# Causal masking of the row maximum moved from mask matmuls on the tensor engine into masked max reductions on the vector engine

A Trainium2 kernel in raw Bass, reviewed for correctness before it was run.

## The reference

~~~python
import numpy as np
import jax
import jax.numpy as jnp
def _softmax(x, axis=-1):
    return jax.nn.softmax(x, axis=axis)
def _gelu(x):
    return jax.nn.gelu(x, approximate=True)
def _silu(x):
    return jax.nn.silu(x)
def _sigmoid(x):
    return jax.nn.sigmoid(x)
def _layernorm(x, axis=-1, eps=1e-05):
    m = jnp.mean(x, axis=axis, keepdims=True)
    v = jnp.var(x, axis=axis, keepdims=True)
    return (x - m) / jnp.sqrt(v + eps)
def _scatter_add(tgt, idx, src, axis=0):
    return tgt.at[idx].add(src)
def _segment_sum(src, seg, n):
    return jax.ops.segment_sum(src, seg, n)
kernel_name = 'mk_seq_preln_d1_jaxref_r8_dc0886'
def setup_inputs(seed: int=0):
    np.random.seed(seed)
    _w = jnp.asarray
    def _L0_attn_setup():
        import jax, jax.numpy as jnp
        import numpy as np
        B, L, D = (2, 256, 128)
        H, HD = (16, 64)
        LD = 32
        key = jax.random.key(seed)
        ks = jax.random.split(key, 6)
        s = lambda fan_in: 1.0 / np.sqrt(fan_in)
        x_bld = jax.random.normal(ks[0], (B, L, D), dtype=jnp.float32)
        Wq = jax.random.normal(ks[1], (D, H, HD), dtype=jnp.float32) * s(D)
        Wkv_down = jax.random.normal(ks[2], (D, LD), dtype=jnp.float32) * s(D)
        Wk_up = jax.random.normal(ks[3], (LD, H, HD), dtype=jnp.float32) * s(LD)
        Wv_up = jax.random.normal(ks[4], (LD, H, HD), dtype=jnp.float32) * s(LD)
        Wout = jax.random.normal(ks[5], (H, HD, D), dtype=jnp.float32) * s(H * HD)
        return {'x_bld': x_bld, 'Wq': Wq, 'Wkv_down': Wkv_down, 'Wk_up': Wk_up, 'Wv_up': Wv_up, 'Wout': Wout}
    _L0_attn_in = _L0_attn_setup()
    def _L0_ffn_setup():
        import jax, jax.numpy as jnp
        import numpy as np
        TEMPERATURE = 0.5
        CAPACITY_FACTOR = 1.25
        TOP_K = 1
        key = jax.random.key(seed)
        ks = jax.random.split(key, 5)
        B, S, D, H, E = (4, 256, 128, 256, 8)
        s = 0.02
        return {'x': jax.random.normal(ks[0], (B, S, D), jnp.float32), 'gate_w': jax.random.normal(ks[1], (E, D), jnp.float32) * s, 'gate_b': jnp.zeros((E,), jnp.float32), 'rms_w': jnp.ones((E,), jnp.float32), 'w1': jax.random.normal(ks[2], (E, D, H), jnp.float32) * s, 'b1': jnp.zeros((E, H), jnp.float32), 'w2': jax.random.normal(ks[3], (E, H, D), jnp.float32) * s, 'b2': jnp.zeros((E, D), jnp.float32)}
    _L0_ffn_in = _L0_ffn_setup()
    _d = {'L0_attn_x_bld': _L0_attn_in['x_bld'], 'L0_attn_Wq': _L0_attn_in['Wq'], 'L0_attn_Wkv_down': _L0_attn_in['Wkv_down'], 'L0_attn_Wk_up': _L0_attn_in['Wk_up'], 'L0_attn_Wv_up': _L0_attn_in['Wv_up'], 'L0_attn_Wout': _L0_attn_in['Wout'], 'L0_ffn_gate_w': _L0_ffn_in['gate_w'], 'L0_ffn_gate_b': _L0_ffn_in['gate_b'], 'L0_ffn_rms_w': _L0_ffn_in['rms_w'], 'L0_ffn_w1': _L0_ffn_in['w1'], 'L0_ffn_b1': _L0_ffn_in['b1'], 'L0_ffn_w2': _L0_ffn_in['w2'], 'L0_ffn_b2': _L0_ffn_in['b2']}
    _x0 = _d['L0_attn_x_bld']
    _d['L0_attn_x_bld'] = jax.random.normal(jax.random.fold_in(jax.random.key(seed), 1), (32, 256, 128), dtype=_x0.dtype)
    del _x0
    return _d
def reference(L0_attn_x_bld, L0_attn_Wq, L0_attn_Wkv_down, L0_attn_Wk_up, L0_attn_Wv_up, L0_attn_Wout, L0_ffn_gate_w, L0_ffn_gate_b, L0_ffn_rms_w, L0_ffn_w1, L0_ffn_b1, L0_ffn_w2, L0_ffn_b2):
    def _L0_attn_ref(x_bld, Wq, Wkv_down, Wk_up, Wv_up, Wout):
        import jax, jax.numpy as jnp
        import numpy as np
        B, L, D = (2, 256, 128)
        H, HD = (16, 64)
        LD = 32
        q_blhd = jnp.einsum('bld,dhk->blhk', x_bld, Wq)
        latent_bll = jnp.einsum('bld,dc->blc', x_bld, Wkv_down)
        k_blhd = jnp.einsum('blc,chk->blhk', latent_bll, Wk_up)
        v_blhd = jnp.einsum('blc,chk->blhk', latent_bll, Wv_up)
        attn = jnp.einsum('bqhd,bkhd->bhqk', q_blhd, k_blhd) / jnp.sqrt(jnp.asarray(HD, dtype=x_bld.dtype))
        l = x_bld.shape[1]
        mask = (jnp.arange(l)[None, :] <= jnp.arange(l)[:, None])[None, None]
        neg_inf = jnp.finfo(attn.dtype).min
        attn = jax.nn.softmax(jnp.where(mask, attn, neg_inf), axis=-1)
        y_blhd = jnp.einsum('bhqk,bkhd->bqhd', attn, v_blhd)
        return jnp.einsum('bqhd,hdo->bqo', y_blhd, Wout)
    def _L0_ffn_ref(x, gate_w, gate_b, rms_w, w1, b1, w2, b2):
        import jax, jax.numpy as jnp
        import numpy as np
        TEMPERATURE = 0.5
        CAPACITY_FACTOR = 1.25
        TOP_K = 1
        B, S, D = x.shape
        E = gate_w.shape[0]
        xf = x.reshape(-1, D)
        N = xf.shape[0]
        logits = xf @ gate_w.T + gate_b
        eps = jnp.finfo(logits.dtype).eps
        ms = jnp.mean(logits * logits, axis=-1, keepdims=True)
        logits = logits * jax.lax.rsqrt(ms + eps) * rms_w
        gates = jax.nn.softmax(logits / TEMPERATURE, axis=-1)
        g, idx = jax.lax.top_k(gates, TOP_K)
        g, idx = (g[:, 0], idx[:, 0])
        capacity = min(int(np.ceil(N * TOP_K / E * CAPACITY_FACTOR)), N)
        counts = jnp.zeros((E,), jnp.int32).at[idx].add(1)
        active = (counts > 0) & (capacity >= 1)
        mask = active[idx].astype(gates.dtype)
        masked = g * mask
        norm_g = masked / (masked + 1e-06)
        h = jax.nn.gelu(jnp.einsum('nd,edh->neh', xf, w1) + b1, approximate=False)
        y = jnp.einsum('neh,ehd->ned', h, w2) + b2
        out = (y * norm_g[:, None, None]).sum(axis=1)
        return out.reshape(B, S, D)
    x = L0_attn_x_bld
    x = x + _L0_attn_ref(_layernorm(x, axis=-1), L0_attn_Wq, L0_attn_Wkv_down, L0_attn_Wk_up, L0_attn_Wv_up, L0_attn_Wout)
    x = x + _L0_ffn_ref(_layernorm(x, axis=-1), L0_ffn_gate_w, L0_ffn_gate_b, L0_ffn_rms_w, L0_ffn_w1, L0_ffn_b1, L0_ffn_w2, L0_ffn_b2)
    return x
_drawn_inputs = setup_inputs
def setup_inputs(seed=0):
    import zlib
    import numpy as np
    out = dict(_drawn_inputs(seed))
    spreads = {'L0_ffn_gate_b': (0.0, 0.1),
     'L0_ffn_rms_w': (1.0, 0.2),
     'L0_ffn_b1': (0.0, 0.1),
     'L0_ffn_b2': (0.0, 0.1)}
    factors = {}
    for name, (base, spread) in spreads.items():
        noise = np.random.default_rng([zlib.crc32(name.encode()), seed]).standard_normal(out[name].shape)
        drawn = base * np.exp(spread * noise) if base else spread * noise
        out[name] = jnp.asarray(drawn.astype(out[name].dtype))
    for name, factor in factors.items():
        out[name] = (out[name] * factor).astype(out[name].dtype)
    return out
~~~

## The kernel before

This version passed the check below.

Parts that the change does not touch are left out, as marked.

~~~python
import concourse.bass as bass
from concourse import mybir
from contextlib import ExitStack
def preln_block(nc, x, Wq, Wkv, Wk_up, Wv_up, Wout, gate_w, gate_b, rms_w, w1, b1, w2, b2, out):
    F32, F32R, BF16 = mybir.dt.float32, mybir.dt.float32r, mybir.dt.bfloat16
    ALU, ACT, AX = mybir.AluOpType, mybir.ActivationFunctionType, mybir.AxisListType
    B, L, D = x.shape
    _, H, HD = Wq.shape
    C = Wkv.shape[1]
    E, _, FH = w1.shape
    P = 128
    G = P // C
    NG = H // G
    QT = L // P
    NT = B * QT
    NBUF = 3
    PR = 6
    HC = E * FH // P
    CH = 512
    CT = CH // P
    NC = NT // CT
    SQ = NT // 4
    FIRST = SQ // 4
    EPS = 1e-5
    MASKED = -1.0e30
    KS = 3 * C
    PG = G * L + G * P
    assert QT == 2 and D == P and B % NBUF == 2
    x_tiles = x.rearrange("b (s p) d -> p (b s) d", p=P)
    out_tiles = out.rearrange("b (s p) d -> p (b s) d", p=P)
    keep = ExitStack()
    with keep:
        def sem(name):
            return keep.enter_context(nc.semaphore(name))
        def sb(name, shape, dt=F32):
            return keep.enter_context(nc.sbuf_tensor(name, shape, dt))
        X = sb("X", [P, NT, D])
        stats = sb("stats", [P, NT, 6])
        mv = sb("mv", [P, NT, 2])
        std = sb("std", [P, NT])
        rstd = sb("rstd", [P, NT])
        ident = sb("ident", [P, P])
        w1_raw = sb("w1_raw", [P, E, FH])
        w2_raw = sb("w2_raw", [P, HC, D])
        banks = [keep.enter_context(nc.psum_tensor(f"bank{i}", [P, 512], F32)) for i in range(2)]
        SA = keep.enter_context(nc.psum_tensor("scores_q", [P, 3, 512], F32))
        SB_ = keep.enter_context(nc.psum_tensor("scores_k", [P, 3, 512], F32))
        Qs = [sb(f"Qstack{i}", [P, H, L], F32R) for i in range(NBUF)]
        Ls = [sb(f"Lstack{i}", [P, L], F32R) for i in range(NBUF)]
        Ln = [sb(f"latent{i}", [P, QT, C], F32) for i in range(NBUF)]
        Pr = [sb(f"probs{i}", [P, PG + G * P], F32) for i in range(PR)]
        xn = sb("xn", [P, QT, D], F32)
        xnT = sb("xnT", [P, L], F32)
        q_hi = sb("q_hi", [P, NG, L], F32R)
        q_lo = sb("q_lo", [P, NG, L], F32R)
        nmax = sb("nmax", [P, H, QT], F32)
        m_hi = sb("m_hi", [H * QT, P], F32R)
        m_lo = sb("m_lo", [H * QT, P], F32R)
        O = sb("O", [P, NG, L], F32)
        On = sb("On", [P, NG, L], F32)
        rden = sb("rden", [P, L], F32)
        rdb = sb("rdb", [P, NG, L], F32)
        wq_sb = Pr[0][:, 0:H * HD]
        wk_sb = Pr[1][0:C, 0:H * HD]
        wv_sb = Pr[2][0:C, 0:H * HD]
        wo_sb = Pr[3][:, 0:H * HD].rearrange("p (g o) -> p g o", o=D)
        wqT = Pr[4][:, 0:H * HD].rearrange("p (g d) -> p g d", d=D)
        wkT = Pr[5][:, 0:H * C].rearrange("p (g s c) -> p g s c", s=2, c=C)
        wvT = Pr[5][:, H * C:H * C + H // 2 * C].rearrange("p (g c) -> p g c", c=C)
        wlat = sb("wlat", [P, 3, C], F32)
        A = sb("A", [P, H, C], F32)
        Wvo = sb("Wvo", [P, NG, D], F32)
        ident_b = sb("ident_b", [P, P], BF16)
        mask = sb("mask", [P, G, P], BF16)
        one_t = sb("one_t", [P, NG, C], F32)
        neg_half = sb("neg_half", [P, SQ], F32)
        x_in = [sem(f"x_in{i}") for i in range(5)]
        wq_in, wk_in, wo_in, lat_in, ffn_in = sem("wq_in"), sem("wk_in"), sem("wo_in"), sem("lat_in"), sem("ffn_in")
        consts, zeroed = sem("consts"), sem("zeroed")
        masks_set, ones_set, selects_begun, shuffles_begun = sem("masks_set"), sem("ones_set"), sem("selects_begun"), sem("shuffles_begun")
        k_zeroed, wT_ready, wT_copied, v_copied = sem("k_zeroed"), sem("wT_ready"), sem("wT_copied"), sem("v_copied")
        A_ready, A_copied, vo_ready, vo_copied = sem("A_ready"), sem("A_copied"), sem("vo_ready"), sem("vo_copied")
        var_ready, rstd_done = sem("var_ready"), sem("rstd_done")
        stats_done, aggr_done = sem("stats_done"), sem("aggr_done")
        xn_ready, xT_ready, xT_copied = sem("xn_ready"), sem("xT_ready"), sem("xT_copied")
        lat_ready, lat_hi_done, lat_lo_done = sem("lat_ready"), sem("lat_hi_done"), sem("lat_lo_done")
        q_ready, q_hi_done, q_lo_done = sem("q_ready"), sem("q_hi_done"), sem("q_lo_done")
        q_stacked = [sem(f"q_stacked{i}") for i in range(NBUF)]
        m_stacked = [sem(f"m_stacked{i}") for i in range(NBUF)]
        scores_ready, max_done = sem("scores_ready"), sem("max_done")
        mT_ready, mhi_done, m_done = sem("mT_ready"), sem("mhi_done"), sem("m_done")
        scoresT_ready, exp_done, masked, summed = sem("scoresT_ready"), sem("exp_done"), sem("masked"), sem("summed")
# ... lines 93 to 110 left out
        NH, RU, LAG = 4, 4, 2
# ... lines 112 to 165 left out
        def chunks(eng, step):
            for c in range(2):
                step(c, 0, c, True)
            with eng.Fori(1, NC // 2 - 1) as r:
                for u in range(2):
                    step(2 * r + u, r, u, True)
            for c in range(NC - 2, NC):
                step(c, c // 2, c % 2, c + 1 < NC)
        def after(c, k):
            return not isinstance(c, int) or c >= k
        with nc.Block() as block:
            @block.sync
            def _(sp):
# ... lines 179 to 199 left out
                def stack_m(b, r, u):
                    sp.wait_ge(m_done, b + 1)
                    for k, src in enumerate((m_hi, m_lo)):
                        sp.dma_start(Qs[u][KS + k:KS + k + 1, :, :].rearrange("o h (s q) -> o (h s) q", q=P).bitcast(F32),
                                     src[:, :].bitcast(F32)).then_inc(m_stacked[u], 16)
                stack_q(0, 0, 0)
                stack_q(1, 0, 1)
                stack_m(0, 0, 0)
                def step(i, r, u, ahead):
                    if ahead >= 2:
                        stack_q(i + 2, *turn(r, u, 2))
                    if ahead:
                        stack_m(i + 1, *turn(r, u, 1))
                batches(sp, step)
                def chunk_step(c, r, u, more):
                    sp.wait_ge(y_done, c + 1)
                    sp.dma_start(out_tiles[:, bass.ds(c * CT, CT), :], y[u][:, :, :]).then_inc(stored[u], 16)
                chunks(sp, chunk_step)
                for u in range(2):
                    sp.wait_ge(stored[u], 16 * (NC // 2))
            @block.gpsimd
            def _(pool):
                pool.memset(ident[:, :], 0.0).then_inc(zeroed, 1)
                pool.memset(mask[:, :, :], 0.0).then_inc(zeroed, 1)
                pool.memset(one_t[:, :, :], 1.0).then_inc(zeroed, 1)
                pool.memset(neg_half[:, :], -0.5).then_inc(zeroed, 1)
                pool.memset(ones[:, :], 1.0).then_inc(zeroed, 1)
                pool.memset(euler[:, :], 2.718281828459045).then_inc(zeroed, 1)
                pool.wait_ge(zeroed, 6)
                pool.affine_select(out=ident[:, :], in_=ident[:, :], compare_op=ALU.not_equal, fill=1.0, base=0,
                                   pattern=[[-1, P]], channel_multiplier=1).then_inc(consts, 1)
                def root(first, n, ready):
                    pool.wait_ge(var_ready, ready)
                    pool.tensor_tensor(rstd[:, first:first + n], std[:, first:first + n], neg_half[:, 0:n],
                                       ALU.pow).then_inc(rstd_done, 1)
                root(0, FIRST, 1)
                pool.affine_select(out=mask[:, :, :], in_=mask[:, :, :], compare_op=ALU.is_ge, fill=MASKED, base=0,
                                   pattern=[[0, G], [-1, P]], channel_multiplier=1).then_inc(consts, 1)
                W = C // NG
                pool.affine_select(out=one_t[:, :, :], in_=one_t[:, :, :], compare_op=ALU.is_ge, fill=0.0, base=0,
                                   pattern=[[-W, NG], [1, C]], channel_multiplier=0).then_inc(masks_set, 1)
                pool.wait_ge(masks_set, 1)
                pool.affine_select(out=one_t[:, :, :], in_=one_t[:, :, :], compare_op=ALU.is_ge, fill=0.0, base=W - 1,
                                   pattern=[[W, NG], [-1, C]], channel_multiplier=0).then_inc(consts, 1)
                pool.wait_ge(consts, 3)
                pool.tensor_copy(ident_b[:, :], ident[:, :]).then_inc(consts, 1)
                root(FIRST, SQ - FIRST, 2)
                def mask_probs(b, t, u):
                    pool.wait_ge(exp_done, NG * b + t + 1)
                    pool.sem_inc(selects_begun, 1)
                    blocks = Pr[(NG * u + t) % PR][:, :].rearrange("p (n q) -> p n q", q=P)
                    for part in (blocks[:, 0:2 * G:2, :], blocks[:, 2 * G:3 * G, :]):
                        ins = pool.affine_select(out=part, in_=part, compare_op=ALU.is_ge, fill=0.0, base=0,
                                                 pattern=[[0, G], [1, P]], channel_multiplier=-1)
                    ins.then_inc(masked, 1)
                def sum_probs(b, t, u):
                    blocks = Pr[(NG * u + t) % PR][:, :].rearrange("p (n q) -> p n q", q=P)
                    pool.wait_ge(masked, NG * b + t + 1)
                    pool.tensor_tensor(blocks[:, 3 * G:4 * G, :], blocks[:, 1:2 * G:2, :], blocks[:, 2 * G:3 * G, :],
                                       ALU.add).then_inc(summed, 1)
                def divide(b):
                    pool.wait_ge(o_copied, NG * b + NG)
                    pool.wait_ge(rdb_done, b + 1)
# ... lines 263 to 298 left out
            def _(act):
# ... lines 300 to 323 left out
                def high_latents(b, u):
                    act.wait_ge(lat_ready, b + 1)
                    act.activation(Ls[u][0:KS, :], banks[0][0:KS, 0:L], ACT.Copy)
                    act.activation(Ln[u][:, :, :].rearrange("p s c -> p (s c)"), banks[0][:, L:L + QT * C],
                                   ACT.Copy).then_inc(lat_hi_done, 1)
                def high_queries(b, before):
# ... lines 330 to 340 left out
                def exps(b, t, u):
# ... lines 342 to 344 left out
                    if t < 2 and later(b, 2):
                        act.wait_ge(d_ready, b - 1)
                    bank = score_banks(b, t)
                    act.activation(Pr[(NG * u + t) % PR][:, 0:PG], bank[:, :, :].rearrange("p a q -> p (a q)"), ACT.Exp).then_inc(exp_done, 1)
                copy_xT(0)
                high_latents(0, 0)
# ... lines 351 to 382 left out
                batches(act, step)
                def chunk_step(c, r, u, more):
                    for k in range(HC):
                        if more and k == 10:
                            high_x(c + 1, 1 - u)
                        act.wait_ge(up_ready, HC * c + k + 1)
                        if k >= NH or after(c, 1):
                            act.wait_ge(down_done, HC * c + k + 1 - NH)
                        act.activation(h_hi[k % NH][:, :], up_banks[k % RU], ACT.Gelu,
                                       bias=b1_col[:, k:k + 1]).then_inc(hhi_done, 1)
                        act.activation(hid[k % NH][:, :], up_banks[k % RU], ACT.Gelu,
                                       bias=b1_col[:, k:k + 1]).then_inc(hid_done, 1)
                chunks(act, chunk_step)
            @block.vector
            def _(dve):
                dve.memset(wkT, 0.0).then_inc(k_zeroed, 1)
                for u in range(NBUF):
                    ins = dve.memset(Ls[u][KS:P, :].bitcast(F32), 1.0)
                ins.then_inc(ones_set, 1)
                def token_stats(piece, load, first, n):
                    dve.wait_ge(x_in[load], 16)
                    for k in range(first, first + n):
                        ins = dve.bn_stats(stats[:, k, :], X[:, k, :])
                    ins.then_inc(stats_done, 1)
                    dve.wait_ge(stats_done, piece + 1)
                    for k in range(first, first + n):
                        ins = dve.bn_aggr(mv[:, k, :], stats[:, k, :])
                    ins.then_inc(aggr_done, 1)
                    dve.wait_ge(aggr_done, piece + 1)
                    dve.tensor_scalar(std[:, first:first + n], mv[:, first:first + n, 1], EPS, None,
                                      ALU.add).then_inc(var_ready, 1)
                def normalize(b):
                    if later(b, 1):
                        dve.wait_ge(xT_ready, b)
                    for s in range(QT):
                        n = bass.ds(b * QT + s, 1)
                        ins = dve.tensor_scalar(xn[:, s, :], X[:, n, :].rearrange("p o d -> p (o d)"),
                                                mv[:, n, 0:1].rearrange("p o d -> p (o d)"), rstd[:, n],
                                                ALU.subtract, ALU.mult)
                    ins.then_inc(xn_ready, 1)
                def low_latents(b, u):
                    dve.wait_ge(lat_hi_done, b + 1)
                    dve.tensor_tensor(Ls[u][2 * C:KS, :], banks[0][2 * C:KS, 0:L], Ls[u][2 * C:KS, :].bitcast(F32),
                                      ALU.subtract).then_inc(lat_lo_done, 1)
                def low_queries(b):
                    for k in range(2):
                        dve.wait_ge(q_hi_done, 2 * b + k + 1)
                        dve.tensor_tensor(q_lo[:, 2 * k:2 * k + 2, :].rearrange("p t q -> p (t q)"), banks[1 - k][:, :],
                                          q_hi[:, 2 * k:2 * k + 2, :].rearrange("p t q -> p (t q)").bitcast(F32),
                                          ALU.subtract).then_inc(q_lo_done, 1)
                def maxima(b, t):
                    bank = query_banks(b, t)
                    dve.wait_ge(scores_ready, NG * b + t + 1)
                    if t == 0 and later(b, 1):
                        dve.wait_ge(mT_ready, b)
                    dve.tensor_reduce(nmax[:, G * t:G * t + G, 0], bank[:, 0, :].rearrange("p (j k) -> p j k", k=P),
                                      axis=AX.X, op=ALU.max, negate=True)
                    dve.tensor_reduce(nmax[:, G * t:G * t + G, 1], bank[:, 1:3, :].rearrange("p a (j k) -> p (a j) k", k=L),
                                      axis=AX.X, op=ALU.max, negate=True).then_inc(max_done, 1)
                def split_max(b, r, u):
                    dve.wait_ge(mT_ready, b + 1)
                    if later(b, 1):
                        rr, uu = turn(r, u, -1)
                        dve.wait_ge(m_stacked[uu], 32 * (rr + 1))
                    dve.tensor_copy(m_hi[:, :], banks[1][0:H * QT, 0:P]).then_inc(mhi_done, 1)
                    dve.wait_ge(mhi_done, b + 1)
                    dve.tensor_tensor(m_lo[:, :], banks[1][0:H * QT, 0:P], m_hi[:, :].bitcast(F32), ALU.subtract).then_inc(m_done, 1)
                def invert_sums(b):
                    dve.wait_ge(d_ready, b + 1)
                    if later(b, 1):
                        dve.wait_ge(rdb_done, b)
                    dve.reciprocal(rden[:, :], banks[0][:, 0:L]).then_inc(rden_done, 1)
                def spread_sums(b):
                    dve.wait_ge(rden_done, b + 1)
                    if later(b, 1):
                        dve.wait_ge(on_done, b)
# ... lines 459 to 462 left out
                def residual(b):
                    dve.wait_ge(out_ready, b + 1)
                    xb = X[:, bass.ds(b * QT, QT), :]
                    dve.tensor_tensor(xb, banks[0][:, 0:L].rearrange("p (s d) -> p s d", d=D), xb, ALU.add).then_inc(x1_done, 1)
                def chunk_stats(c, u):
                    for k in range(CT):
# ... lines 469 to 476 left out
                    dve.wait_ge(fv, 6 * c + 1)
                    dve.tensor_scalar(var_eps[:, :], mv2[u][:, :, 1], EPS, None, ALU.add).then_inc(var_done, 1)
                def normalize_chunk(c, u):
                    dve.wait_ge(rstd2_done, c + 1)
# ... lines 481 to 490 left out
                def gate_in(c):
                    dve.wait_ge(lg_ready, c + 1)
                    parts = bank_x(c)[:, 0:CT * 2 * E].rearrange("p (j a e) -> p j a e", a=2, e=E)
                    dve.tensor_tensor(lg2[:, :, :], parts[:, :, 0, :], gate_bc[:, 0:1, :].to_broadcast([P, CT, E]),
                                      ALU.add).then_inc(bias_added, 1)
                    dve.wait_ge(bias_added, c + 1)
                    dve.tensor_tensor(lg[:, :, :], lg2[:, :, :], parts[:, :, 1, :], ALU.add).then_inc(fv, 1)
                    dve.wait_ge(fv, 6 * c + 2)
                    dve.tensor_tensor(lg2[:, :, :], lg[:, :, :], lg[:, :, :], ALU.mult).then_inc(fv, 1)
                    dve.wait_ge(fv, 6 * c + 3)
                    dve.tensor_reduce(g[:, :], lg2[:, :, :], axis=AX.X, op=ALU.add).then_inc(fv, 1)
                    dve.wait_ge(fv, 6 * c + 4)
                    dve.tensor_scalar(ms[:, :], g[:, :], 1.0 / E, 1.1920928955078125e-07, ALU.mult, ALU.add).then_inc(ms_done, 1)
                def gate_max(c):
                    dve.wait_ge(rms_done, c + 1)
# ... lines 506 to 508 left out
                    dve.wait_ge(fv, 6 * c + 6)
                    dve.tensor_reduce(zmax[:, :], lg[:, :, :], axis=AX.X, op=ALU.max).then_inc(gate_step, 1)
                    dve.wait_ge(gate_step, 5 * c + 1)
                    dve.tensor_tensor(z[:, :, :], lg[:, :, :], zmax[:, :].unsqueeze(2).to_broadcast([P, CT, E]), ALU.subtract).then_inc(z_done, 1)
                def gate_out(c, u):
                    dve.wait_ge(ez_done, c + 1)
                    dve.tensor_reduce(ms[:, :], ez[:, :, :], axis=AX.X, op=ALU.add).then_inc(gate_step, 1)
                    dve.wait_ge(gate_step, 5 * c + 2)
                    dve.reciprocal(g[:, :], ms[:, :]).then_inc(gate_step, 1)
                    dve.wait_ge(gate_step, 5 * c + 3)
                    dve.tensor_scalar(zmax[:, :], g[:, :], 1e-06, None, ALU.add).then_inc(gate_step, 1)
                    dve.wait_ge(gate_step, 5 * c + 4)
                    dve.reciprocal(ms[:, :], zmax[:, :]).then_inc(gate_step, 1)
# ... lines 522 to 527 left out
                def add_bias(c, u):
                    dve.wait_ge(down_done, HC * c + HC)
                    if after(c, 1):
                        dve.wait_ge(yT_turned, c)
                    dve.tensor_scalar(yT[:, :], sum_banks[u][:, :], b2_col[:, :], None, ALU.add).then_inc(yT_done, 1)
                def finish(c, r, u):
                    dve.wait_ge(yT_turned, c + 1)
# ... lines 535 to 537 left out
                    for k in range(CT):
                        n = bass.ds(c * CT + k, 1)
                        ins = dve.scalar_tensor_tensor(y[u][:, k, :], bank_y[:, k * D:k * D + D], norm[u][:, k:k + 1],
                                                       X[:, n, :].rearrange("p o d -> p (o d)"), ALU.mult, ALU.add)
                    ins.then_inc(y_done, 1)
                def low_weights(k):
# ... lines 544 to 549 left out
                    dve.wait_ge(gwh_done, 1)
                    dve.tensor_tensor(gw_parts[:, 1, :], banks[0][:, HC:HC + E], gw_parts[:, 0, :].bitcast(F32), ALU.subtract)
                    dve.tensor_copy(gate_bc[:, 0, :], banks[0][:, HC + E:HC + 2 * E])
                    dve.tensor_scalar(gate_bc[:, 1, :], banks[0][:, HC + 2 * E:HC + 3 * E], 2.0, None, ALU.mult)
                    dve.tensor_copy(b1_col[:, :], banks[0][:, 0:HC])
                    dve.tensor_copy(b2_col[:, :], banks[0][:, D:D + 1]).then_inc(small_done, 1)
                token_stats(0, 0, 0, FIRST)
                dve.wait_ge(rstd_done, 1)
                normalize(0)
                normalize(1)
                low_latents(0, 0)
                token_stats(1, 1, FIRST, SQ - FIRST)
                low_queries(0)
                low_latents(1, 1)
                low_queries(1)
                dve.wait_ge(rstd_done, 2)
                normalize(2)
                for t in range(NG):
                    maxima(0, t)
                split_max(0, 0, 0)
                def step(i, r, u, ahead):
                    if later(i, 1):
                        invert_sums(i - 1)
                    for t in range(NG):
                        if ahead:
                            maxima(i + 1, t)
                        if t == 0 and later(i, 1):
                            spread_sums(i - 1)
                        if isinstance(i, int) and i < 3:
                            token_stats(2 + 4 * i + t, i + 2, SQ * (i + 1) + SQ // 4 * t, SQ // 4)
                        if t == 0 and ahead >= 2:
                            low_latents(i + 2, (u + 2) % NBUF)
                        if t == 1 and ahead >= 2:
                            low_queries(i + 2)
                        if t == 1 and ahead == 1:
# ... lines 585 to 633 left out
            def _(pe):
                pe.wait_ge(consts, 1)
                pe.wait_ge(wq_in, 16)
                for g in range(H // 2):
                    pe.transpose(SB_[:, g // 4, g % 4 * D:g % 4 * D + D], wq_sb[:, g * P:g * P + P], ident[:, :])
                pe.wait_ge(wk_in, 32)
                for v, w in enumerate((wk_sb, wv_sb)):
                    for g in range(H // 2):
                        at = (v * H // 2 + g) * C
                        ins = pe.transpose(SB_[:, 2, at:at + C], w[:, g * P:g * P + P], ident[0:C, 0:C])
                ins.then_inc(wT_ready, 1)
                def weights_A():
                    pe.wait_ge(wT_copied, 3)
                    for g in range(H // 2):
                        ins = pe.matmul(SA[:, 0, g * 2 * C:g * 2 * C + 2 * C], wqT[:, g, :],
                                        wkT[:, g, :, :].rearrange("p s c -> p (s c)"), start=True, stop=True)
                    ins.then_inc(A_ready, 1)
                def weights_vo():
                    pe.wait_ge(wo_in, 16)
                    pe.wait_ge(v_copied, 1)
                    for h in range(H):
                        g, s, t, j = h // 2, h % 2, h // G, h % G
                        rows = slice(HD * s, HD * s + HD)
                        ins = pe.matmul(SB_[C * j:C * j + C, s, t * D:t * D + D], wvT[rows, g, :], wo_sb[rows, g, :],
                                        start=True, stop=True)
                    ins.then_inc(vo_ready, 1)
                def transpose_x(b):
                    pe.wait_ge(xn_ready, b + 1)
                    for s in range(QT):
                        ins = pe.transpose(banks[0][:, s * P:s * P + P], xn[:, s, :], ident[:, :])
                    ins.then_inc(xT_ready, 1)
                def latents(b):
                    pe.wait_ge(xT_copied, b + 1)
                    pe.matmul(banks[0][0:KS, 0:L], wlat[:, :, :].rearrange("p k c -> p (k c)"), xnT[:, :], start=True, stop=True)
                    for s in range(QT):
                        ins = pe.matmul(banks[0][:, L + s * C:L + s * C + C], xnT[:, s * P:s * P + P], wlat[:, 0, :],
                                        start=True, stop=True)
                    ins.then_inc(lat_ready, 1)
                def queries(b, k):
                    for t in range(2 * k, 2 * k + 2):
                        ins = pe.matmul(banks[1 - k][:, t % 2 * L:t % 2 * L + L],
                                        A[:, G * t:G * t + G, :].rearrange("p h c -> p (h c)"), xnT[:, :], start=True, stop=True)
                    ins.then_inc(q_ready, 1)
                def scores(b, t, u):
                    bank = query_banks(b, t)
                    pe.matmul(bank[:, 0, :], ident_b[:, :], mask[:, :, :].rearrange("p j k -> p (j k)"), start=True, stop=False,
                              skip_group_check=True)
                    for a_ in range(2):
                        pe.matmul(bank[:, 1 + a_, :].rearrange("p (j k) -> p j k", k=L)[:, :, P:L], ident_b[:, :],
                                  mask[:, 0:2, :], start=True, stop=False, skip_group_check=True)
                    for j in range(G):
                        h = G * t + j
                        pe.matmul(bank[:, 0, j * P:j * P + P], Qs[u][0:KS, h, 0:P], Ls[u][0:KS, 0:P],
                                  start=False, stop=True, skip_group_check=True)
                        ins = pe.matmul(bank[:, 1 + j // 2, j % 2 * L:j % 2 * L + L], Qs[u][0:KS, h, P:L], Ls[u][0:KS, :],
                                        start=False, stop=True, skip_group_check=True)
                    ins.then_inc(scores_ready, 1)
                def scores_T(b, t, u):
                    K = KS + 2
                    bank = score_banks(b, t)
                    for a_ in range(2):
                        h = G * t + 2 * a_
                        pe.matmul(bank[:, a_, :], Ls[u][0:K, 0:P], Qs[u][0:K, h:h + 2, :].rearrange("p h q -> p (h q)"),
                                  start=True, stop=True)
                    pe.matmul(bank[:, 2, :], Ls[u][0:K, P:L], Qs[u][0:K, G * t:G * t + G, P:L],
                              start=True, stop=True).then_inc(scoresT_ready, 1)
                def parts(u, t):
                    p = Pr[(4 * u + t) % PR]
                    for j in range(G):
                        yield 0, j, p[:, j * L:j * L + L], slice(0, L)
                    for j in range(G):
                        yield 1, j, p[:, G * L + j * P:G * L + j * P + P], slice(P, L)
                def weigh(b, t, u, bank):
                    pe.wait_ge(masked, NG * b + t + 1)
                    for s, j, p, q in parts(u, t):
                        ins = pe.matmul(bank[C * j:C * j + C, q], Ln[u][:, s, :], p, start=(s == 0), stop=(s == 1),
                                        skip_group_check=True)
                    ins.then_inc(o_ready, 1)
                def sums(b, u, bank, ts):
                    for t in ts:
                        pe.wait_ge(summed, NG * b + t + 1)
                        blocks = Pr[(NG * u + t) % PR][:, :].rearrange("p (n q) -> p n q", q=P)
                        for j in range(G):
                            last = 3 * G + j
                            ins = pe.matmul(bank[C * j:C * j + C, 0:L], one_t[:, t, :], blocks[:, 2 * j:last + 1:last - 2 * j, :],
                                            start=(t == 0), stop=(t == NG - 1), skip_group_check=True)
                    if ts[-1] == NG - 1:
                        ins.then_inc(d_ready, 1)
                def project(b, bank):
                    pe.wait_ge(on_done, b + 1)
                    for s in range(QT):
                        for t in range(NG):
                            ins = pe.matmul(bank[:, s * D:s * D + D], On[:, t, s * P:s * P + P], Wvo[:, t, :],
                                            start=(t == 0), stop=(t == NG - 1))
                    ins.then_inc(out_ready, 1)
                def transpose_max():
                    pe.transpose(banks[1][0:H * QT, 0:P], nmax[:, :, :].rearrange("p h s -> p (h s)"),
                                 ident[:, :]).then_inc(mT_ready, 1)
                def transpose_chunk(c):
                    pe.wait_ge(xn2_done, c + 1)
                    if after(c, 1):
                        pe.wait_ge(ms_done, c)
                    for k in range(CT):
                        ins = pe.transpose(bank_x(c)[:, k * P:k * P + P], xn2[:, k, :], ident[:, :])
                    ins.then_inc(xT2_ready, 1)
                def logits(c, u):
                    pe.wait_ge(xlo_done, c + 1)
                    for k in range(CT):
                        tok = slice(k * P, k * P + P)
                        at = k * 2 * E
                        pe.matmul(bank_x(c)[:, at:at + 2 * E], x_hi[u][:, tok], gw_parts[:, :, :].rearrange("p a e -> p (a e)"),
                                  start=True, stop=False, skip_group_check=True)
                        ins = pe.matmul(bank_x(c)[:, at:at + E], x_lo[u][:, tok], gw_parts[:, 0, :], start=False, stop=True,
                                        skip_group_check=True)
                    ins.then_inc(lg_ready, 1)
                def up(c, k, u):
# ... lines 750 to 762 left out
                def turn_y(c):
# ... lines 764 to 766 left out
                    for j in range(CT):
                        ins = pe.transpose(bank_y[:, j * D:j * D + D], yT[:, j * P:j * P + P], ident[:, :])
                    ins.then_inc(yT_turned, 1)
                def turn_small():
                    pe.wait_ge(gw_in, 48)
                    pe.wait_ge(b2_in, 16)
                    pe.wait_ge(b1_in, 16)
                    pe.transpose(banks[0][:, 0:HC], b1_rows[:, :], ident[0:HC, 0:HC])
                    pe.transpose(banks[0][:, HC:HC + E], gw[:, :], ident[0:E, 0:E])
                    pe.matmul(banks[0][:, HC + E:HC + 3 * E], ones[0:1, :], gate_rows[:, :, :].rearrange("o a e -> o (a e)"), start=True, stop=True)
                    pe.matmul(banks[0][:, D:D + 1], b2_rows[:, :], ones[:, 0:1], start=True, stop=True).then_inc(small_ready, 1)
                transpose_x(0)
                pe.wait_ge(lat_in, 48)
                latents(0)
                weights_A()
                pe.wait_ge(A_copied, 1)
                queries(0, 0)
                pe.wait_ge(lat_lo_done, 1)
                queries(0, 1)
                weights_vo()
                pe.wait_ge(q_lo_done, 2)
                transpose_x(1)
                latents(1)
                queries(1, 0)
                pe.wait_ge(lat_lo_done, 2)
                queries(1, 1)
                pe.wait_ge(consts, 4)
                pe.wait_ge(ones_set, 1)
                pe.wait_ge(vo_copied, 1)
                pe.wait_ge(q_stacked[0], 16 * 3 * G)
                for t in range(NG):
                    if t >= 2:
                        pe.wait_ge(max_done, t - 1)
                    scores(0, t, 0)
                pe.wait_ge(max_done, NG)
                pe.wait_ge(q_lo_done, 4)
                transpose_max()
                def step(i, r, u, ahead):
                    r1, u1 = turn(r, u, 1)
                    for t in range(NG):
                        if ahead:
                            if t == 0:
                                pe.wait_ge(q_stacked[u1], 16 * 3 * G * (r1 + 1))
                            pe.wait_ge(max_done, NG * (i + 1) + t)
                            scores(i + 1, t, u1)
                        if t == 0:
# ... lines 813 to 861 left out
                    if ahead:
                        pe.wait_ge(max_done, NG * (i + 2))
                        transpose_max()
                    sums(i, u, banks[0], range(2, NG))
# ... lines 866 to 899 left out
_INS = ["L0_attn_x_bld", "L0_attn_Wq", "L0_attn_Wkv_down", "L0_attn_Wk_up", "L0_attn_Wv_up", "L0_attn_Wout", "L0_ffn_gate_w",
        "L0_ffn_gate_b", "L0_ffn_rms_w", "L0_ffn_w1", "L0_ffn_b1", "L0_ffn_w2", "L0_ffn_b2"]
def kernel(**inputs):
# ... lines 903 to 905 left out
    from concourse.bass_utils import run_bass_kernel_spmd as _run
    nc = _bacc.Bacc("TRN2", target_bir_lowering=False, num_devices=1)
    arrays, args = {}, []
    for name in _INS:
        a = _np.ascontiguousarray(inputs[name])
        arrays[f"in_{name}"] = a
        args.append(nc.dram_tensor(f"in_{name}", a.shape, _mybir.dt.from_np(a.dtype), kind="ExternalInput").ap())
    shape = inputs["L0_attn_x_bld"].shape
    args.append(nc.dram_tensor("out_0", shape, _mybir.dt.float32, kind="ExternalOutput").ap())
# ... lines 915 to 918 left out
~~~

## The change

The kernel needs each query row's causal maximum before the exponentials. Earlier, bf16 identity matmuls added the mask to PSUM ahead of the score matmuls. The new version writes plain scores to PSUM and lets `tensor_tensor_reduce` add one shared fp32 mask and take the maximum in a single vector instruction per head and query tile, which saves three matmuls per group. The stored maximum is now positive, so the constant rows of `Ls` become -1.0 and the transposed score matmul still subtracts it.

~~~diff
--- before.py
+++ after.py
@@ -52,9 +52,9 @@
         xn = sb("xn", [P, QT, D], F32)
         xnT = sb("xnT", [P, L], F32)
         q_hi = sb("q_hi", [P, NG, L], F32R)
         q_lo = sb("q_lo", [P, NG, L], F32R)
-        nmax = sb("nmax", [P, H, QT], F32)
+        qmax = sb("qmax", [P, H, QT], F32)
         m_hi = sb("m_hi", [H * QT, P], F32R)
         m_lo = sb("m_lo", [H * QT, P], F32R)
         O = sb("O", [P, NG, L], F32)
         On = sb("On", [P, NG, L], F32)
@@ -69,10 +69,10 @@
         wvT = Pr[5][:, H * C:H * C + H // 2 * C].rearrange("p (g c) -> p g c", c=C)
         wlat = sb("wlat", [P, 3, C], F32)
         A = sb("A", [P, H, C], F32)
         Wvo = sb("Wvo", [P, NG, D], F32)
-        ident_b = sb("ident_b", [P, P], BF16)
-        mask = sb("mask", [P, G, P], BF16)
+        mask = sb("mask", [P, L])
+        scratch = sb("scratch", [P, L])
         one_t = sb("one_t", [P, NG, C], F32)
         neg_half = sb("neg_half", [P, SQ], F32)
         x_in = [sem(f"x_in{i}") for i in range(5)]
         wq_in, wk_in, wo_in, lat_in, ffn_in = sem("wq_in"), sem("wk_in"), sem("wo_in"), sem("lat_in"), sem("ffn_in")
@@ -219,9 +219,9 @@
                     sp.wait_ge(stored[u], 16 * (NC // 2))
             @block.gpsimd
             def _(pool):
                 pool.memset(ident[:, :], 0.0).then_inc(zeroed, 1)
-                pool.memset(mask[:, :, :], 0.0).then_inc(zeroed, 1)
+                pool.memset(mask[:, :], 0.0).then_inc(zeroed, 1)
                 pool.memset(one_t[:, :, :], 1.0).then_inc(zeroed, 1)
                 pool.memset(neg_half[:, :], -0.5).then_inc(zeroed, 1)
                 pool.memset(ones[:, :], 1.0).then_inc(zeroed, 1)
                 pool.memset(euler[:, :], 2.718281828459045).then_inc(zeroed, 1)
@@ -232,18 +232,16 @@
                     pool.wait_ge(var_ready, ready)
                     pool.tensor_tensor(rstd[:, first:first + n], std[:, first:first + n], neg_half[:, 0:n],
                                        ALU.pow).then_inc(rstd_done, 1)
                 root(0, FIRST, 1)
-                pool.affine_select(out=mask[:, :, :], in_=mask[:, :, :], compare_op=ALU.is_ge, fill=MASKED, base=0,
-                                   pattern=[[0, G], [-1, P]], channel_multiplier=1).then_inc(consts, 1)
+                pool.affine_select(out=mask[:, :], in_=mask[:, :], compare_op=ALU.is_ge, fill=MASKED, base=P,
+                                   pattern=[[-1, L]], channel_multiplier=1).then_inc(consts, 1)
                 W = C // NG
                 pool.affine_select(out=one_t[:, :, :], in_=one_t[:, :, :], compare_op=ALU.is_ge, fill=0.0, base=0,
                                    pattern=[[-W, NG], [1, C]], channel_multiplier=0).then_inc(masks_set, 1)
                 pool.wait_ge(masks_set, 1)
                 pool.affine_select(out=one_t[:, :, :], in_=one_t[:, :, :], compare_op=ALU.is_ge, fill=0.0, base=W - 1,
                                    pattern=[[W, NG], [-1, C]], channel_multiplier=0).then_inc(consts, 1)
-                pool.wait_ge(consts, 3)
-                pool.tensor_copy(ident_b[:, :], ident[:, :]).then_inc(consts, 1)
                 root(FIRST, SQ - FIRST, 2)
                 def mask_probs(b, t, u):
                     pool.wait_ge(exp_done, NG * b + t + 1)
                     pool.sem_inc(selects_begun, 1)
@@ -396,9 +394,9 @@
             @block.vector
             def _(dve):
                 dve.memset(wkT, 0.0).then_inc(k_zeroed, 1)
                 for u in range(NBUF):
-                    ins = dve.memset(Ls[u][KS:P, :].bitcast(F32), 1.0)
+                    ins = dve.memset(Ls[u][KS:P, :].bitcast(F32), -1.0)
                 ins.then_inc(ones_set, 1)
                 def token_stats(piece, load, first, n):
                     dve.wait_ge(x_in[load], 16)
                     for k in range(first, first + n):
@@ -434,12 +432,14 @@
                     bank = query_banks(b, t)
                     dve.wait_ge(scores_ready, NG * b + t + 1)
                     if t == 0 and later(b, 1):
                         dve.wait_ge(mT_ready, b)
-                    dve.tensor_reduce(nmax[:, G * t:G * t + G, 0], bank[:, 0, :].rearrange("p (j k) -> p j k", k=P),
-                                      axis=AX.X, op=ALU.max, negate=True)
-                    dve.tensor_reduce(nmax[:, G * t:G * t + G, 1], bank[:, 1:3, :].rearrange("p a (j k) -> p (a j) k", k=L),
-                                      axis=AX.X, op=ALU.max, negate=True).then_inc(max_done, 1)
+                    for j in range(G):
+                        dve.tensor_tensor_reduce(scratch[:, P:L], bank[:, 0, j * P:j * P + P], mask[:, P:L], 1.0, MASKED,
+                                                 ALU.add, ALU.max, qmax[:, G * t + j, 0:1])
+                        ins = dve.tensor_tensor_reduce(scratch[:, :], bank[:, 1 + j // 2, j % 2 * L:j % 2 * L + L], mask[:, :], 1.0,
+                                                       MASKED, ALU.add, ALU.max, qmax[:, G * t + j, 1:2])
+                    ins.then_inc(max_done, 1)
                 def split_max(b, r, u):
                     dve.wait_ge(mT_ready, b + 1)
                     if later(b, 1):
                         rr, uu = turn(r, u, -1)
@@ -563,8 +563,9 @@
                 low_latents(1, 1)
                 low_queries(1)
                 dve.wait_ge(rstd_done, 2)
                 normalize(2)
+                dve.wait_ge(consts, 3)
                 for t in range(NG):
                     maxima(0, t)
                 split_max(0, 0, 0)
                 def step(i, r, u, ahead):
@@ -675,19 +676,14 @@
                                         A[:, G * t:G * t + G, :].rearrange("p h c -> p (h c)"), xnT[:, :], start=True, stop=True)
                     ins.then_inc(q_ready, 1)
                 def scores(b, t, u):
                     bank = query_banks(b, t)
-                    pe.matmul(bank[:, 0, :], ident_b[:, :], mask[:, :, :].rearrange("p j k -> p (j k)"), start=True, stop=False,
-                              skip_group_check=True)
-                    for a_ in range(2):
-                        pe.matmul(bank[:, 1 + a_, :].rearrange("p (j k) -> p j k", k=L)[:, :, P:L], ident_b[:, :],
-                                  mask[:, 0:2, :], start=True, stop=False, skip_group_check=True)
                     for j in range(G):
                         h = G * t + j
                         pe.matmul(bank[:, 0, j * P:j * P + P], Qs[u][0:KS, h, 0:P], Ls[u][0:KS, 0:P],
-                                  start=False, stop=True, skip_group_check=True)
+                                  start=True, stop=True)
                         ins = pe.matmul(bank[:, 1 + j // 2, j % 2 * L:j % 2 * L + L], Qs[u][0:KS, h, P:L], Ls[u][0:KS, :],
-                                        start=False, stop=True, skip_group_check=True)
+                                        start=True, stop=True)
                     ins.then_inc(scores_ready, 1)
                 def scores_T(b, t, u):
                     K = KS + 2
                     bank = score_banks(b, t)
@@ -726,9 +722,9 @@
                             ins = pe.matmul(bank[:, s * D:s * D + D], On[:, t, s * P:s * P + P], Wvo[:, t, :],
                                             start=(t == 0), stop=(t == NG - 1))
                     ins.then_inc(out_ready, 1)
                 def transpose_max():
-                    pe.transpose(banks[1][0:H * QT, 0:P], nmax[:, :, :].rearrange("p h s -> p (h s)"),
+                    pe.transpose(banks[1][0:H * QT, 0:P], qmax[:, :, :].rearrange("p h s -> p (h s)"),
                                  ident[:, :]).then_inc(mT_ready, 1)
                 def transpose_chunk(c):
                     pe.wait_ge(xn2_done, c + 1)
                     if after(c, 1):
@@ -789,9 +785,8 @@
                 latents(1)
                 queries(1, 0)
                 pe.wait_ge(lat_lo_done, 2)
                 queries(1, 1)
-                pe.wait_ge(consts, 4)
                 pe.wait_ge(ones_set, 1)
                 pe.wait_ge(vo_copied, 1)
                 pe.wait_ge(q_stacked[0], 16 * 3 * G)
                 for t in range(NG):
~~~

## The check

The check is the build for the chip, then a run in the instruction-level simulator with its race detector on. The run must end, and the outputs must be finite and agree with the reference within bounds. The ways it can end:

A. it passes
B. a data race: two accesses to the same memory (SBUF, PSUM or DRAM) that nothing orders, a PSUM bank conflict among them
C. a semaphore race: a wait that different increments can meet, or an increment or clear that is not ordered with a wait and can change what the wait sees
D. deadlock or hang: instructions wait on each other for ever, whether the build finds the cycle, the simulator stops, or the run times out
E. NaN or inf turns up in an output or on the way
F. wrong values: finite, but they differ from the reference by more than the check allows
G. a read of memory that was never written or still holds another tile's data, or an access out of bounds
H. the build refuses the kernel: no space, an operand or instruction that the hardware rules do not allow, or a check of the builder such as low-precision accumulation
I. the chip stops the program with an error

## The review, before the run

**Scratch output, the least trusted place.** Each `maxima` call issues eight `tensor_tensor_reduce` instructions. All write `scratch[:, P:L]` or `scratch[:, :]`, and no wait stands between them.
- Across groups the writes are ordered. `scores(i + 1, t, u1)` waits `max_done >= NG * (i + 1) + t`, and `maxima` waits `scores_ready`.
- Inside one group the eight writes are same-engine write-after-write. Nothing ever reads `scratch`, so no value depends on their order.
- The old `maxima` had two reductions but only the second incremented `max_done`, and it passed. So an engine's later completion is taken to cover its earlier instructions.
- PE also wrote one PSUM region twice without a wait: the mask matmul, then the `start=False` matmul. That passed too.
- No vector-engine write-after-write without a wait is visible in the old code. `invert_sums` even waits on `rdb_done` before rewriting `rden`. If the detector counts same-engine overlapping writes, it fires here.

**Mask geometry.** The select keeps 0 where `P + p - k >= 0`.
- For the second query tile, q = 128 + p, so keys k <= q are kept.
- For the first tile, `mask[:, P:L]` has k = 128 + k', so k' <= p is kept. Both are causal.
- One mask serves every head. Masked entries become -1e30 plus a small score. The reduction starts at `MASKED`, and every row has an allowed key.

**Sign.** `qmax` is +max. `Ls[u][KS:P]` is -1.0, and `scores_T` uses K = `KS + 2`, so rows KS and KS+1 give -m_hi - m_lo. Multiplying by -1 loses nothing. `scores` reads only `0:KS`.

**Semaphore `consts`.** Increments are ident, mask and the second `one_t` select, three in all. The visible waits are 1 on PE and 3 on DVE. The wait that depended on the removed fourth increment, PE's 4, is gone, and so is Pool's 3 before the copy.
- PE reads `one_t` in `sums`. DVE waits `consts` 3, then increments `max_done`, and PE waits `max_done >= NG` before `transpose_max()` and the first step. The read is ordered transitively.
- `ones` was set before the first `consts` increment, because Pool waits `zeroed` 6.
- There is no new cycle. Pool's three increments need only `var_ready` 1, which DVE's first `token_stats` supplies earlier.

**PSUM.** Each score matmul is now a closed group, `start=True, stop=True`.
- Four 128-column blocks fill bank 0. Two 256-column blocks fill each of banks 1 and 2, so nothing is read unwritten.
- A later `start` clears only written bits in the bank, not data (the Trainium skill's PSUM page), and nothing accumulates afterwards. `weights_A` already packs closed groups this way.
- Bank reuse is guarded by `max_done`, now on the last of the eight reads. It still rises once per t, so NG per batch as before.

**`qmax` coverage and reuse.** j and t cover all 16 heads, and columns 0 and 1 are both written before the transpose. Rewriting in the next batch waits `mT_ready` at t == 0.

**Instruction form.** The inputs are one PSUM tensor and one SBUF tensor, both fp32 from partition 0, with shapes [128,128] or [128,256]. The accumulator is [128,1]. Only one tensor input is in PSUM, as the Trainium skill's PSUM page requires. The positional order scale, scalar, op0, op1, accumulator looks natural but cannot be confirmed here.

**Space.** `mask` and `scratch` take 2 KiB per partition. They replace 1 KiB plus 256 B, so growth is 768 B. The visible buffers total about 181 KiB against roughly 208 KiB usable. The hidden feed-forward buffers are unknown.

**Numerics.** The maximum sees the same F32R products as before. The exponentials and the select after them are unchanged.

The doubt is whether unsynchronised `scratch` writes count as a race. In-order completion and the PE precedent weigh slightly towards no.

Chances: A 0.55, B 0.32, C 0.01, D 0.01, E 0.01, F 0.03, G 0.01, H 0.05, I 0.01.

Forecast: A.

## The result

The version failed with a data race.

~~~text
RaceCondition: Single-core race (core 0)
WRITE(scratch) without proper synchronization with prior op WRITE(scratch) which is DVE instruction #51, but this WRITE is only synchronized with DVE instructions through #46.
Prior Instruction I-1762 : DVE TENSOR_TENSOR_REDUCE_ADD_MAX wait:S[scores_ready]>=1 out=[dt.float32@scratch_set+128:[[256, 128], [1, 128]], dt.float32@qmax_set:[[32, 128], [1, 1]]] in=[dt.float32@scores_q_set:[[1536, 128], [1, 128]], dt.float32@mask_set+128:[[256, 128], [1, 128]], -1000000000000000000000000000000, 1] isa_opcode=174 verify=True op_name=TENSOR_TENSOR_REDUCE_ADD_MAX rd1_en=True subdim=0 shape=CustomDveShape.TTSS imm2=0.0 row=1 perf_max=0 stateful=False 
Current Instruction I-1763 : DVE TENSOR_TENSOR_REDUCE_ADD_MAX out=[dt.float32@scratch_set:[[256, 128], [1, 256]], dt.float32@qmax_set+1:[[32, 128], [1, 1]]] in=[dt.float32@scores_q_set+512:[[1536, 128], [1, 256]], dt.float32@mask_set:[[256, 128], [1, 256]], -1000000000000000000000000000000, 1] isa_opcode=174 verify=True op_name=TENSOR_TENSOR_REDUCE_ADD_MAX rd1_en=True subdim=0 shape=CustomDveShape.TTSS imm2=0.0 row=1 perf_max=0 stateful=False 
~~~

## The repair

A later version passed the same check. Against the failing version:

~~~diff
--- before.py
+++ after.py
@@ -65,28 +65,28 @@
         wv_sb = Pr[2][0:C, 0:H * HD]
         wo_sb = Pr[3][:, 0:H * HD].rearrange("p (g o) -> p g o", o=D)
         wqT = Pr[4][:, 0:H * HD].rearrange("p (g d) -> p g d", d=D)
         wkT = Pr[5][:, 0:H * C].rearrange("p (g s c) -> p g s c", s=2, c=C)
         wvT = Pr[5][:, H * C:H * C + H // 2 * C].rearrange("p (g c) -> p g c", c=C)
         wlat = sb("wlat", [P, 3, C], F32)
         A = sb("A", [P, H, C], F32)
         Wvo = sb("Wvo", [P, NG, D], F32)
         mask = sb("mask", [P, L])
-        scratch = sb("scratch", [P, L])
         one_t = sb("one_t", [P, NG, C], F32)
         neg_half = sb("neg_half", [P, SQ], F32)
         x_in = [sem(f"x_in{i}") for i in range(5)]
         wq_in, wk_in, wo_in, lat_in, ffn_in = sem("wq_in"), sem("wk_in"), sem("wo_in"), sem("lat_in"), sem("ffn_in")
         consts, zeroed = sem("consts"), sem("zeroed")
         masks_set, ones_set, selects_begun, shuffles_begun = sem("masks_set"), sem("ones_set"), sem("selects_begun"), sem("shuffles_begun")
         k_zeroed, wT_ready, wT_copied, v_copied = sem("k_zeroed"), sem("wT_ready"), sem("wT_copied"), sem("v_copied")
         A_ready, A_copied, vo_ready, vo_copied = sem("A_ready"), sem("A_copied"), sem("vo_ready"), sem("vo_copied")
         var_ready, rstd_done = sem("var_ready"), sem("rstd_done")
+        maxima_begun = sem("maxima_begun")
         stats_done, aggr_done = sem("stats_done"), sem("aggr_done")
         xn_ready, xT_ready, xT_copied = sem("xn_ready"), sem("xT_ready"), sem("xT_copied")
         lat_ready, lat_hi_done, lat_lo_done = sem("lat_ready"), sem("lat_hi_done"), sem("lat_lo_done")
         q_ready, q_hi_done, q_lo_done = sem("q_ready"), sem("q_hi_done"), sem("q_lo_done")
         q_stacked = [sem(f"q_stacked{i}") for i in range(NBUF)]
         m_stacked = [sem(f"m_stacked{i}") for i in range(NBUF)]
         scores_ready, max_done = sem("scores_ready"), sem("max_done")
         mT_ready, mhi_done, m_done = sem("mT_ready"), sem("mhi_done"), sem("m_done")
         scoresT_ready, exp_done, masked, summed = sem("scoresT_ready"), sem("exp_done"), sem("masked"), sem("summed")
@@ -427,23 +427,25 @@
                         dve.wait_ge(q_hi_done, 2 * b + k + 1)
                         dve.tensor_tensor(q_lo[:, 2 * k:2 * k + 2, :].rearrange("p t q -> p (t q)"), banks[1 - k][:, :],
                                           q_hi[:, 2 * k:2 * k + 2, :].rearrange("p t q -> p (t q)").bitcast(F32),
                                           ALU.subtract).then_inc(q_lo_done, 1)
                 def maxima(b, t):
                     bank = query_banks(b, t)
                     dve.wait_ge(scores_ready, NG * b + t + 1)
                     if t == 0 and later(b, 1):
                         dve.wait_ge(mT_ready, b)
+                    dve.sem_inc(maxima_begun, 1)
                     for j in range(G):
-                        dve.tensor_tensor_reduce(scratch[:, P:L], bank[:, 0, j * P:j * P + P], mask[:, P:L], 1.0, MASKED,
-                                                 ALU.add, ALU.max, qmax[:, G * t + j, 0:1])
-                        ins = dve.tensor_tensor_reduce(scratch[:, :], bank[:, 1 + j // 2, j % 2 * L:j % 2 * L + L], mask[:, :], 1.0,
-                                                       MASKED, ALU.add, ALU.max, qmax[:, G * t + j, 1:2])
+                        first, second = bank[:, 0, j * P:j * P + P], bank[:, 1 + j // 2, j % 2 * L:j % 2 * L + L]
+                        dve.tensor_tensor_reduce(first, first, mask[:, P:L], 1.0, MASKED, ALU.add, ALU.max,
+                                                 qmax[:, G * t + j, 0:1])
+                        ins = dve.tensor_tensor_reduce(second, second, mask[:, :], 1.0, MASKED, ALU.add, ALU.max,
+                                                       qmax[:, G * t + j, 1:2])
                     ins.then_inc(max_done, 1)
                 def split_max(b, r, u):
                     dve.wait_ge(mT_ready, b + 1)
                     if later(b, 1):
                         rr, uu = turn(r, u, -1)
                         dve.wait_ge(m_stacked[uu], 32 * (rr + 1))
                     dve.tensor_copy(m_hi[:, :], banks[1][0:H * QT, 0:P]).then_inc(mhi_done, 1)
                     dve.wait_ge(mhi_done, b + 1)
                     dve.tensor_tensor(m_lo[:, :], banks[1][0:H * QT, 0:P], m_hi[:, :].bitcast(F32), ALU.subtract).then_inc(m_done, 1)
~~~

## Which parts matter

Each of these was run through the same check:

- only the part of the repair at lines 84 to 84 (from `stats_done, aggr_done = sem("stats_done"), sem("aggr_done")`) of the failing version: failed with a data race, as before
- the repair without its part at lines 74 to 74 (from `scratch = sb("scratch", [P, L])`) of the failing version: passed the check

## Why

**The fault.** In the failing version every reduction in `maxima` needs somewhere to put its elementwise sum. All of them were given the same buffer:

- `dve.tensor_tensor_reduce(scratch[:, P:L], bank[:, 0, j * P:j * P + P], mask[:, P:L], ...)`
- `ins = dve.tensor_tensor_reduce(scratch[:, :], bank[:, 1 + j // 2, ...], mask[:, :], ...)`

With P = 128 and L = 256, the first writes columns 128 to 255 and the second writes columns 0 to 255. A group issues eight of these (`G` = 4, two per `j`), and every pair overlaps in columns 128 to 255. No wait stands between them. Only the last one carries `.then_inc(max_done, 1)`.

**Where the message lands.** I-1762 waits for `S[scores_ready]>=1`. Since the wait is `NG * b + t + 1`, that means b = 0 and t = 0. Its accumulator output is `qmax_set` at offset 0, so j = 0. It writes `scratch_set+128`. I-1763 writes `scratch_set` over 256 columns with its accumulator at `qmax_set+1`. That is the second reduction of the same j, so these are the first two reductions of the first `maxima` call.

I-1763 carries no wait. The checker therefore finds it ordered only behind DVE instructions "through #46", while the earlier overlapping write is #51. Program order on one engine did not count as ordering for these writes.

The accumulator outputs are not involved. Each reduction has its own column of `qmax`, and the complaint in the message names only `scratch`.

**What the repair does.** The elementwise sum goes back over its own input, as in `dve.tensor_tensor_reduce(first, first, mask[:, P:L], ...)` and the matching line for `second`. In one group the four `first` slices are disjoint 128-column blocks of bank 0. The four `second` slices are disjoint 256-column halves of banks 1 and 2. No two of the eight instructions write the same bytes.

The banks keep the guard they had. `maxima` waits on `scores_ready` before touching them, and PE waits on `max_done` before writing scores again. The overlap is gone rather than hidden, so this cures the race.

**What the runs of parts decide.**
- Declaring `maxima_begun = sem("maxima_begun")` alone failed as before.
- Leaving out the removal of `scratch = sb("scratch", [P, L])` still passed. Deleting the allocation is tidying.
- What remains is the hunk in `maxima`, and the new destinations there explain the cure.

That hunk also adds `dve.sem_inc(maxima_begun, 1)`. No wait on that semaphore exists: the name is new in the repair and every line that names it is printed. It cannot order the writes through a wait. The repair without that increment was not run, so whether the check needs it for another reason is not settled.

**A second gap.** The shared buffer was also unordered between neighbouring groups in the prologue. PE there waits `max_done` only `if t >= 2`, and then only for `t - 1`. So `scores(0, 1, 0)` does not wait for group 0's maxima, and `maxima(0, 1)` waits only for `scores_ready`. Waits between the eight reductions alone would have left that open (not run). The in-place form removes it too, since `scratch` is no longer written.

Counted on the code, instruction #46 is the subtraction in `low_latents(1, 1)`, and PE's `pe.wait_ge(lat_lo_done, 2)` ahead of the scores carries it to DVE's wait on `scores_ready`.

## On a chip

Probably harmless to the output: nothing reads `scratch`, and the maxima leave through separate `qmax` columns, so the order of these dead writes changes no value; this rests on the code and was not run on a chip. The Trainium skill's page "VectorE: DVE Perf Modes" does report that consecutive vector instructions without a semaphore are unsafe for read-after-write, but it gives no measurement of write-after-write.

## The review in hindsight

The review picked the right buffer and called it the least trusted place, with B at 0.32, but it chose A.

The step that went wrong was "In-order completion and the PE precedent weigh slightly towards no." The old `maxima` shows that the increment on the last instruction covers earlier ones for whoever waits on it. It says nothing about overlapping writes by two instructions with no wait between them, because the two old reductions wrote different columns. The PE case was an accumulation on another engine.

The review had the better evidence in hand: "No vector-engine write-after-write without a wait is visible in the old code." Pool's `pool.wait_ge(masks_set, 1)` between two selects on `one_t`, and `dve.wait_ge(bias_added, c + 1)` and `dve.wait_ge(fv, 6 * c + 2)` on the path that rewrites `lg2`, show the old code waiting on its own engine before it touches the same bytes again. "Nothing ever reads `scratch`" was a reason why values survive, not why the detector would stay silent.

"Across groups the writes are ordered" was also too broad. It holds in `step`, but the prologue's `if t >= 2:` and `pe.wait_ge(max_done, t - 1)` leave neighbouring groups unordered.

The checks of mask geometry, sign, `consts` counts and bank reuse agree with the repaired version, which passed with them unchanged.

## What to carry to other kernels

When an instruction gains a throwaway elementwise output, treat that output as a real write: two vector instructions that write overlapping bytes with no wait that orders them can fail the race check, as here, even when nothing reads the bytes. Give each instruction its own destination, for example its own input slice if nothing needs the input afterwards, and check that the engine may write that dtype there and that the next use of those bytes is ordered by a wait. A passing precedent is weak evidence unless it has the same engine and the same kind of overlap. Check the prologue's waits apart from the loop's.
